# A change to a kernel

A Trainium2 kernel in Tile for eight cores. Each change is traced through the code before it is run; then its result is given, and at the end why.

## The inputs

From the reference program:

~~~python
kernel_name = 'mk_seq_postln_d1_jaxref_r8_7f1e28'
_drawn_inputs = setup_float32
def setup_float32(seed: int=0):
    np.random.seed(seed)
    _w = jnp.asarray
    def _L0_attn_setup():
        import jax, jax.numpy as jnp
        import numpy as np
        HIDDEN = 256
        N_HEADS = 16
        HEAD_DIM = HIDDEN // N_HEADS
        def rotate_half(x):
            x1, x2 = jnp.split(x, 2, axis=-1)
            return jnp.concatenate([-x2, x1], axis=-1)
        key = jax.random.key(0)
        k0, k1, k2, k3, k4 = jax.random.split(key, 5)
        B, S = (1, 256)
        scale = 1.0 / np.sqrt(HIDDEN)
        return {'hidden_states': jax.random.normal(k0, (B, S, HIDDEN), dtype=jnp.float32), 'Wq': jax.random.normal(k1, (HIDDEN, HIDDEN), dtype=jnp.float32) * scale, 'Wk': jax.random.normal(k2, (HIDDEN, HIDDEN), dtype=jnp.float32) * scale, 'Wv': jax.random.normal(k3, (HIDDEN, HIDDEN), dtype=jnp.float32) * scale, 'Wo': jax.random.normal(k4, (HIDDEN, HIDDEN), dtype=jnp.float32) * scale, 'gate': jnp.zeros((1, N_HEADS, 1, 1), dtype=jnp.float32)}
    _L0_attn_in = _L0_attn_setup()
    def _L0_ffn_setup():
        import jax, jax.numpy as jnp
        import numpy as np
        B, S, H = (2, 128, 256)
        E, K, F = (8, 2, 176)
        N_SHARED = 2
        FS = F * N_SHARED
        ROUTED_SCALE = 1.0
        def _swiglu_mlp(x, wg, wu, wd):
            return jax.nn.silu(x @ wg.T) * (x @ wu.T) @ wd.T
        key = jax.random.key(0)
        ks = jax.random.split(key, 8)
        def w(k, shape, fan_in):
            return jax.random.normal(k, shape, jnp.float32) * (1.0 / np.sqrt(fan_in))
        return {'hidden_states': jax.random.normal(ks[0], (B, S, H), jnp.float32), 'gate_weight': w(ks[1], (E, H), H), 'w_gate': w(ks[2], (E, F, H), H), 'w_up': w(ks[3], (E, F, H), H), 'w_down': w(ks[4], (E, H, F), F), 'sw_gate': w(ks[5], (FS, H), H), 'sw_up': w(ks[6], (FS, H), H), 'sw_down': w(ks[7], (H, FS), FS)}
    _L0_ffn_in = _L0_ffn_setup()
    _d = {'L0_attn_hidden_states': _L0_attn_in['hidden_states'], 'L0_attn_Wq': _L0_attn_in['Wq'], 'L0_attn_Wk': _L0_attn_in['Wk'], 'L0_attn_Wv': _L0_attn_in['Wv'], 'L0_attn_Wo': _L0_attn_in['Wo'], 'L0_attn_gate': _L0_attn_in['gate'], 'L0_ffn_gate_weight': _L0_ffn_in['gate_weight'], 'L0_ffn_w_gate': _L0_ffn_in['w_gate'], 'L0_ffn_w_up': _L0_ffn_in['w_up'], 'L0_ffn_w_down': _L0_ffn_in['w_down'], 'L0_ffn_sw_gate': _L0_ffn_in['sw_gate'], 'L0_ffn_sw_up': _L0_ffn_in['sw_up'], 'L0_ffn_sw_down': _L0_ffn_in['sw_down']}
    _x0 = _d['L0_attn_hidden_states']
    _d['L0_attn_hidden_states'] = jax.random.normal(jax.random.fold_in(jax.random.key(0), 1), (4, 512, 256), dtype=_x0.dtype)
    del _x0
    return _d
def setup_float32(seed=0):
    import zlib
    import numpy as np
    out = dict(_drawn_inputs(seed))
    spreads = {'L0_attn_gate': (0.0, 0.742)}
    factors = {}
    for name, (base, spread) in spreads.items():
        noise = np.random.default_rng([zlib.crc32(name.encode()), seed]).standard_normal(out[name].shape)
        drawn = base * np.exp(spread * noise) if base else spread * noise
        out[name] = jnp.asarray(drawn.astype(out[name].dtype))
    for name, factor in factors.items():
        out[name] = (out[name] * factor).astype(out[name].dtype)
    return out
def setup_inputs():
    return {k: jnp.asarray(v).astype(jnp.bfloat16) for k, v in setup_float32(0).items()}
~~~

## The kernel

This version passes the check below. Parts that the changes do not touch are left out, as marked.

~~~python
import numpy as np
import ml_dtypes
from concourse import bass, mybir
from concourse.libnrt import PhysicalAddress
from concourse.replica_groups import get_dma_mask_from_physical, logical_to_physical_core_id
BF = mybir.dt.bfloat16
F32 = mybir.dt.float32
AF = mybir.ActivationFunctionType
OP = mybir.AluOpType
ET = mybir.EngineType
NH, HD, H = 16, 16, 256
E, F, FS = 8, 176, 352
NT = 14
# ... lines 14 to 18 left out
def _constants():
    inv = 1.0 / 10000.0 ** (np.arange(0, H, 2, dtype=np.float32) / np.float32(H))
# ... lines 21 to 27 left out
            sel[(128 * j + p) // F, j, p] = 1.0
    return _bf(rope), _bf(sel.reshape(16, -1))
def kernel(tc, ins, outs):
    nc = tc.nc
    x = ins["L0_attn_hidden_states"]
    out = outs[0]
    rope_np, sel_np = _constants()
    rope_d = nc.inline_tensor(rope_np, name="rope_tab")
    sel_d = nc.inline_tensor(sel_np, name="sel_tab")
    PE, ACT, DVE = ET.PE, ET.Activation, ET.DVE
    U32 = mybir.dt.uint32
    with (
        tc.sbuf_pool(name="sb", bufs=1) as sb,
        tc.sbuf_pool(name="wk", bufs=2) as wk,
        tc.psum_pool(name="ps", bufs=2) as ps,
    ):
        def big(name, shape, dt=F32):
            return ps.tile(shape, dt, name=name, tag="s", bufs=2)
        def side_bank(name, shape, dt=F32):
            return ps.tile(shape, dt, name=name, tag="c", bufs=2)
        def acc_bank(name, shape, dt=F32):
            return ps.tile(shape, dt, name=name, tag="pv", bufs=1)
        def y_bank(name, shape, dt=F32):
            return ps.tile(shape, dt, name=name, tag="y", bufs=1)
        T = {}
        for name, shape in (
# ... lines 54 to 65 stand in the diff
            T[name] = sb.tile(shape, BF, name=name)
        xT, xo, rope, ident, hmask, warm, hm = (T[k] for k in ("xT", "xo", "rope", "ident", "hmask", "warm", "hm"))
        q_r, k_r, va, kf, qf, mblk = (T[k] for k in ("q_r", "k_r", "va", "kf", "qf", "mblk"))
        woT, gwT, wdT, t1, x1, yo, x1T, cwT, recv, sel, cwp = (
            T[k] for k in ("woT", "gwT", "wdT", "t1", "x1", "yo", "x1T", "cwT", "recv", "sel", "cwp")
        )
# ... lines 72 to 78 stand in the diff
        pvs = {}
        V = {}
        qh = {}
        raws = {}
        def start():
            nc.vector.memset(warm[:].bitcast(U32), 0)
            nc.vector.memset(hm[:], 1.0)
            nc.vector.memset(ident[:], 1.0)
            nc.scalar.dma_start(out=T["nWq"][:], in_=halves(ins["L0_attn_Wq"]))
            nc.scalar.dma_start(out=T["nWk"][:], in_=halves(ins["L0_attn_Wk"]))
            nc.scalar.activation(scr[:], warm[:, 0:1], AF.Exp)
            nc.gpsimd.affine_select(
                out=ident[:], in_=ident[:], pattern=[[-1, 128]], base=0, channel_multiplier=1,
                compare_op=OP.is_equal, fill=0.0,
            )
            nc.gpsimd.affine_select(
                out=hm[:], in_=hm[:], pattern=[[-HD, 8]], base=0, channel_multiplier=1, compare_op=OP.is_ge, fill=0.0
            )
            nc.gpsimd.affine_select(
                out=hm[:], in_=hm[:], pattern=[[HD, 8]], base=HD - 1, channel_multiplier=-1, compare_op=OP.is_ge, fill=0.0
            )
            for arm in tc.SwitchCoreId([ET.SP], n=128):
                o = (arm.logical % 2) * 256
                nc.sync.dma_start_transpose(out=xT[:, :, 0:256], in_=x[0, o : o + 256, :])
                nc.sync.dma_start(out=rope[:], in_=rope_d[:, :, o : o + 512])
                nc.sync.dma_start_transpose(out=xT[:, :, 256:512], in_=x[0, 256 - o : 512 - o, :])
                nc.sync.dma_start(out=xo[:], in_=halves(x[0, o : o + 256, :]))
            nc.gpsimd.dma_start(out=T["nWv"][:], in_=halves(ins["L0_attn_Wv"]))
            nc.gpsimd.dma_start(
                out=T["gt"][:], in_=ins["L0_attn_gate"].rearrange("a h b c -> (a b c) h").to_broadcast([128, NH])
            )
            nc.gpsimd.dma_start(out=T["gwn"][:], in_=ins["L0_ffn_gate_weight"][:, :])
            nc.gpsimd.dma_start(out=T["nWo"][:], in_=halves(ins["L0_attn_Wo"]))
            nc.vector.memset(sel[:].bitcast(U32), 0)
# ... lines 113 to 120 stand in the diff
            nc.gpsimd.dma_start(out=T["swdn"][:, :, 0:FS], in_=halves(ins["L0_ffn_sw_down"]))
            for hc in range(2):
                nc.sync.dma_start(
                    out=T["wdn"][:, hc],
                    in_=ins["L0_ffn_w_down"][:, hc * 128 : (hc + 1) * 128, :].rearrange("e p f -> p e f"),
                )
            nc.sync.dma_start_transpose(out=T["wTg"][:], in_=ins["L0_ffn_w_gate"].rearrange("e f h -> (e f) h"))
            nc.sync.dma_start_transpose(out=T["wTu"][:], in_=ins["L0_ffn_w_up"].rearrange("e f h -> (e f) h"))
            nc.sync.dma_start_transpose(out=T["wTsg"][:, :, 0:FS], in_=ins["L0_ffn_sw_gate"][:, :])
            nc.sync.dma_start_transpose(out=T["wTsu"][:, :, 0:FS], in_=ins["L0_ffn_sw_up"][:, :])
            for hc in range(2):
                nc.sync.dma_start_transpose(out=wdT[:, 0:11, hc * 128 : (hc + 1) * 128], in_=wd_flat[:, hc, :])
                nc.sync.dma_start_transpose(out=wdT[:, 11:14, hc * 128 : (hc + 1) * 128], in_=T["swdn"][:, hc, :])
            pwm = y_bank("pwm", [128, 256])
            for _ in range(10):
                nc.tensor.matmul(pwm[:], lhsT=warm[:, 0:128], rhs=warm[:], start=True, stop=True)
        def wtrans(k, eng, alloc):
            p = alloc("pw", [128, 2, H], BF)
            for oc in range(2):
                for hc in range(2):
                    nc.tensor.transpose(
                        p[:, hc, oc * 128 : (oc + 1) * 128], T["n" + k][:, oc, hc * 128 : (hc + 1) * 128], ident[:]
                    )
            eng(T["t" + k][:], p[:])
        def proj(wname, tok0, alloc):
            p = alloc("pq", [128, 2, 256])
            for dc in range(2):
                for hc in range(2):
                    nc.tensor.matmul(
                        p[:, dc, :], lhsT=T["t" + wname][:, hc, dc * 128 : (dc + 1) * 128],
                        rhs=xT[:, hc, tok0 : tok0 + 256], start=(hc == 0), stop=(hc == 1),
                    )
            raw = sb.tile([128, 2, 256], BF, name="raw%s%d" % (wname, tok0))
            nc.scalar.copy(raw[:], p[:])
            raws[wname, tok0] = raw
        def rot(wname, tok0, dst, dst0, dc):
            raw = raws[wname, tok0]
            a = wk.tile([128, 256], BF, name="ra")
            b = wk.tile([128, 256], BF, name="rb")
            nc.vector.tensor_tensor(out=a[:], in0=raw[:, dc, :], in1=rope[:, 0, tok0 : tok0 + 256], op=OP.mult)
            nc.vector.tensor_tensor(out=b[:], in0=raw[:, 1 - dc, :], in1=rope[:, 1, tok0 : tok0 + 256], op=OP.mult)
            nc.vector.tensor_tensor(
                out=dst[:, dc, dst0 : dst0 + 256], in0=a[:], in1=b[:], op=OP.add if dc else OP.subtract
            )
        def mask_q(qt, dc, h0=0, h1=8):
            if (qt, dc) not in qh:
                qh[qt, dc] = sb.tile([128, 8, 128], BF, name="qh%d%d" % (qt, dc))
            nc.vector.tensor_tensor(
                out=qh[qt, dc][:, h0:h1, :],
                in0=q_r[:, dc, qt * 128 : (qt + 1) * 128].unsqueeze(1).to_broadcast([128, h1 - h0, 128]),
                in1=hmask[:, h0:h1, :], op=OP.mult,
            )
        def values(t2, alloc):
            p = alloc("pv_", [128, 2, H])
            for i in range(2):
                tt = t2 * 2 + i
                for hc in range(2):
                    nc.tensor.matmul(
                        p[:, i, :], lhsT=xT[:, hc, tt * 128 : (tt + 1) * 128], rhs=T["tWv"][:, hc, :],
                        start=(hc == 0), stop=(hc == 1),
                    )
            nc.scalar.copy(va[:, t2 * 2 : t2 * 2 + 2, :, 0:HD], p[:].rearrange("p t (h d) -> p t h d", h=NH))
        sc, ex_ = {}, {}
        def scores(u):
            qt, j = divmod(u, 8)
            dc, h0 = j // 4, 2 * (j % 4)
            s = big("s", [128, 4, 2, 128])
            for kt in range(4):
                nc.tensor.matmul(
                    s[:, kt], lhsT=k_r[:, dc, kt * 128 : (kt + 1) * 128], rhs=qh[qt, dc][:, h0 : h0 + 2, :],
                    start=True, stop=True,
                )
            sc[u] = s
        def exps(u):
            e = wk.tile([128, 4, 2, 128], BF, name="e", bufs=4)
            nc.scalar.activation(e[:], sc.pop(u)[:], AF.Exp, scale=0.25)
            ex_[u] = e
        def pv_unit(u):
            qt, j = divmod(u, 8)
            e = ex_.pop(u)
            if qt not in pvs:
                pvs[qt] = (y_bank if qt else acc_bank)("pv%d" % qt, [128, NH, HD + 1])
            for hh in range(2):
# ... lines 204 to 210 stand in the diff
            for src, n in ((q_r, 256), (k_r, 512)):
                V["sq"][n] = sb.tile([128, 2, n], BF, name="sq%d" % n)
                nc.gpsimd.tensor_tensor(out=V["sq"][n][:], in0=src[:], in1=src[:], op=OP.mult)
        def check_norm():
            pn = side_bank("pn", [128, 6, 2, 8])
            for n, t0, nt in ((256, 0, 2), (512, 2, 4)):
                for t in range(nt):
                    for dc in range(2):
                        nc.tensor.matmul(
                            pn[:, t0 + t, dc, :], lhsT=V["sq"][n][:, dc, t * 128 : (t + 1) * 128], rhs=hm[:],
                            start=True, stop=True,
                        )
            V["nmax"] = sb.tile([128, 2], BF, name="nmax")
            for i, a in enumerate((pn[:, 0:2], pn[:, 2:6])):
                nc.vector.tensor_reduce(
                    V["nmax"][:, i : i + 1], a.rearrange("p t c h -> p (t c h)"), axis=mybir.AxisListType.X, op=OP.max
                )
        def check_flag():
            pf = side_bank("pf", [1, 2, 128])
            for i in range(2):
                nc.tensor.matmul(pf[:, i, :], lhsT=V["nmax"][:, i : i + 1], rhs=ident[:], start=True, stop=True)
            top = sb.tile([1, 2], F32, name="ntop")
            flag = sb.tile([1, 1], mybir.dt.int32, name="flag")
            nc.vector.tensor_reduce(top[:], pf[:], axis=mybir.AxisListType.X, op=OP.max)
            nc.vector.tensor_scalar(
                out=flag[:], in0=top[:, 0:1], scalar1=top[:, 1:2], scalar2=16.0 * LIM * LIM, op0=OP.mult, op1=OP.is_gt
            )
            V["flag"] = flag
        def exact_softmax(qt):
            if "reg" not in V:
                V["reg"] = nc.values_load(V["flag"][:], engines=(PE, ACT, DVE), min_val=0, max_val=1)
            with tc.If(V["reg"] != 0):
                mx = wk.tile([128, NH], BF, name="fmx")
                for h in range(NH):
                    s = side_bank("fs", [128, 512])
                    nc.tensor.matmul(
                        s[:], lhsT=qh[qt, h // 8][:, h % 8, :], rhs=k_r[:, h // 8, :], start=True, stop=True
                    )
                    nc.vector.tensor_reduce(mx[:, h : h + 1], s[:], axis=mybir.AxisListType.X, op=OP.max)
                pm = side_bank("fpm", [NH, 128], BF)
                nc.tensor.transpose(pm[:], mx[:], ident[:])
                neg = wk.tile([NH, 128], BF, name="fneg")
                nc.vector.memset(neg[:], -1.0)
                mb = wk.tile([NH, NH, 128], BF, name="fmb")
                nc.vector.tensor_tensor(
                    out=mb[:], in0=pm[:].unsqueeze(1).to_broadcast([NH, NH, 128]),
                    in1=ident[0:NH, 0:NH].unsqueeze(2).to_broadcast([NH, NH, 128]), op=OP.mult,
# ... lines 258 to 264 stand in the diff
                            s[:], lhsT=k_r[:, dc, kt * 128 : (kt + 1) * 128], rhs=qh[qt, dc][:, hh : hh + 4, :],
                            start=True, stop=False,
                        )
                        nc.tensor.matmul(s[:], lhsT=neg[:], rhs=mb[:, h0 : h0 + 4, :], start=False, stop=True)
                        e = wk.tile([128, 512], BF, name="fe")
                        nc.scalar.activation(e[:], s[:], AF.Exp, scale=0.25)
                        nc.tensor.matmul(
# ... lines 272 to 303 stand in the diff
                for dc in range(2):
# ... lines 305 to 311 stand in the diff
                        pm[:, dc, :], lhsT=T["kft"][:, tt, dc, :],
                        rhs=va[:, tt, dc * 8 : dc * 8 + 8, :].rearrange("p h e -> p (h e)"),
                        start=(tt == 0), stop=(tt == 3),
                    )
# ... lines 316 to 329 stand in the diff
                for hc in range(2):
                    nc.tensor.transpose(
                        p[:, hc, oc * 128 : (oc + 1) * 128], T["nWo"][:, oc, hc * 128 : (hc + 1) * 128], ident[:]
                    )
            for hc in range(2):
                nc.tensor.transpose(p[:, hc, H : H + 8], T["gwn"][:, hc * 128 : (hc + 1) * 128], ident[0:8, 0:8])
# ... lines 336 to 384 stand in the diff
            nc.vector.tensor_scalar(out=dst, in0=r, scalar1=mv[:, 0:1], scalar2=rs[:], op0=OP.subtract, op1=OP.mult)
        def attn_c(qt):
            po = (side_bank if qt else acc_bank)("po", [128, H])
            nc.tensor.matmul(po[:], lhsT=ident[:], rhs=xo[:, qt, :], start=True, stop=False)
            for dc in range(2):
                nc.tensor.matmul(po[:], lhsT=V["cT", qt][:, dc, :], rhs=woT[:, dc, :], start=False, stop=(dc == 1))
            ln_a(("l1", qt), po[:])
        def attn_d(qt):
            ln_b(("l1", qt), x1[:, qt, :])
        def router_a(qt):
            pt = side_bank("pxt", [128, 2, 128], BF)
            for hc in range(2):
                nc.tensor.transpose(pt[:, hc, :], x1[:, qt, hc * 128 : (hc + 1) * 128], ident[:])
            nc.vector.tensor_copy(x1T[:, qt], pt[:])
        def router_b(qt):
            pr = side_bank("pr", [128, 8])
            for hc in range(2):
                nc.tensor.matmul(pr[:], lhsT=x1T[:, qt, hc, :], rhs=gwT[:, hc, :], start=(hc == 0), stop=(hc == 1))
            t = {k: wk.tile([128, n], F32, name="rt_" + k) for k, n in
                 (("top", 8), ("lg", 8), ("th", 8), ("dn", 8), ("ex", 8), ("sel2", 8), ("zs", 1), ("nm", 1), ("den", 1))}
            nc.vector.tensor_copy(t["lg"][:], pr[:])
            nc.vector.max(out=t["top"][:], in_=t["lg"][:])
            nc.vector.tensor_scalar(out=t["nm"][:], in0=t["top"][:, 0:1], scalar1=-0.5, scalar2=None, op0=OP.mult)
            V["rt", qt] = t
        def router_exp(qt):
            t = V["rt", qt]
            nc.scalar.activation(t["th"][:], t["lg"][:], AF.Tanh, bias=t["nm"][:], scale=0.5)
        def router_w(qt):
            t = V["rt", qt]
            nc.vector.tensor_scalar(out=t["dn"][:], in0=t["th"][:], scalar1=-1.0, scalar2=1.0, op0=OP.mult, op1=OP.add)
            nc.vector.reciprocal(t["dn"][:], t["dn"][:])
            nc.vector.scalar_tensor_tensor(
                out=t["ex"][:], in0=t["th"][:], scalar=1.0, in1=t["dn"][:], op0=OP.add, op1=OP.mult,
                accum_out=t["zs"][:],
            )
            nc.vector.scalar_tensor_tensor(
                out=t["sel2"][:], in0=t["lg"][:], scalar=t["top"][:, 1:2], in1=t["ex"][:], op0=OP.is_ge, op1=OP.mult,
                accum_out=t["den"][:],
            )
            den = t["den"]
            nc.vector.scalar_tensor_tensor(out=den[:], in0=t["zs"][:], scalar=1e-20, in1=den[:], op0=OP.mult, op1=OP.add)
            nc.vector.reciprocal(den[:], den[:])
            nc.vector.tensor_scalar(out=cwp[:, qt, 0:8], in0=t["sel2"][:], scalar1=den[:], scalar2=None, op0=OP.mult)
        def router_t(qt):
            pc = side_bank("pcw", [128, 128], BF)
            nc.tensor.transpose(pc[:], cwp[:, qt, :], ident[:])
            nc.vector.tensor_copy(cwT[:, qt], pc[:])
        m = {}
        def units(u0):
            return min(4, NT - u0)
        def gate_up(qt, u0, part=None):
            n = units(u0)
            if ("p", qt, u0) not in m:
                m["p", qt, u0] = big("pgu", [128, 2, 4, 128])
            p = m["p", qt, u0]
            for ki, k in enumerate(("g", "u")):
                if part is not None and ki != part:
                    continue
                for i in range(n):
                    j = u0 + i
                    for hc in range(2):
                        lw = (
                            T["wT" + k][:, hc, j * 128 : (j + 1) * 128] if j < 11
                            else T["wTs" + k][:, hc, (j - 11) * 128 : (j - 10) * 128]
                        )
                        nc.tensor.matmul(p[:, ki, i, :], lhsT=lw, rhs=x1T[:, qt, hc, :], start=(hc == 0), stop=(hc == 1))
        def act_unit(qt, u0):
            n, p = units(u0), m["p", qt, u0]
            a = wk.tile([128, 4, 128], BF, name="ma", bufs=3)
            nc.scalar.activation(a[:, 0:n], p[:, 0, 0:n], AF.Silu)
            u = wk.tile([128, 4, 128], BF, name="mu", bufs=3)
            nc.scalar.copy(u[:, 0:n], p[:, 1, 0:n])
            m["au", qt, u0] = (a, u)
        def glu(qt, u0):
            n, (a, u) = units(u0), m["au", qt, u0]
            b = wk.tile([128, 4, 128], BF, name="mb", bufs=4)
            nc.vector.tensor_tensor(out=b[:, 0:n], in0=a[:, 0:n], in1=u[:, 0:n], op=OP.mult)
            m["b", qt, u0] = b
        def weight_b(qt, u0):
            pb = acc_bank("pb", [128, 4, 128])
            for i in range(min(4, 11 - u0)):
                nc.tensor.matmul(
                    pb[:, i, :], lhsT=sel[:, (u0 + i) * 128 : (u0 + i + 1) * 128], rhs=cwT[:, qt], start=True, stop=True
                )
            m["pb", qt, u0] = pb
        def weigh(qt, u0):
            n = min(4, 11 - u0)
            hT = wk.tile([128, 4, 128], BF, name="mh", bufs=3)
            nc.vector.tensor_tensor(
                out=hT[:, 0:n], in0=m["b", qt, u0][:, 0:n], in1=m["pb", qt, u0][:, 0:n], op=OP.mult
            )
            m["h", qt, u0] = hT
        def down(qt, u0, last=False):
            if ("py", qt) not in V:
                V["py", qt] = (side_bank if qt else y_bank)("py", [128, H])[:]
            py = V["py", qt]
            if u0 == 0:
                nc.tensor.matmul(py, lhsT=ident[:], rhs=x1[:, qt, :], start=True, stop=False)
            for i in range(units(u0)):
                j = u0 + i
                src = m["h" if j < 11 else "b", qt, u0]
                nc.tensor.matmul(py, lhsT=src[:, i, :], rhs=wdT[:, j, :], start=False, stop=(last and i == units(u0) - 1))
        with tc.manual_schedule(engines={ACT}):
            with tc.manual_schedule(engines={PE, DVE}):
                start()
                wtrans("Wq", nc.scalar.copy, big)
                wtrans("Wk", nc.vector.tensor_copy, big)
                proj("Wq", 0, side_bank)
                proj("Wk", 0, side_bank)
                wtrans("Wv", nc.scalar.copy, acc_bank)
                proj("Wk", 256, big)
                rot("Wq", 0, q_r, 0, 0)
                mask_q(0, 0, 0, 4)
                rot("Wk", 0, k_r, 0, 0)
                rot("Wk", 256, k_r, 256, 0)
                values(0, side_bank)
# ... lines 501 to 532 stand in the diff
                        scores(g + 1)
                    if g and g != 8:
                        pv_unit(g - 1)
                    if g in side:
# ... lines 537 to 602 stand in the diff
                    if qt == 1:
                        ln_a(("l2", 1), V["py", 1])
                        ln_b(("l2", 1), yo[:, 1, :])
                    nc.scalar.dma_start(out=outr[qt, :, 0, :], in_=yo[:, qt, :])
                    for arm in tc.SwitchCoreId([ET.Pool, ET.SP], n=256):
                        node = arm.pa.node_id
                        rank = arm.logical % 8
                        first = arm.logical - rank
                        phys = [logical_to_physical_core_id(first + r, node, trn_type="TRN2") for r in range(8)]
                        if rank:
                            pa = PhysicalAddress.from_phys(phys[0])
                            cc.remote_dma(
                                recv[:, qt, rank, :], yo[:, qt, :], remote_sem=cc.sems[qt], pid=pa.pnc, routing_id=pa.rid,
                                dma_engine_mask=get_dma_mask_from_physical(phys[rank], phys[0]),
                            )
                        else:
                            if qt == 0:
                                cc.wait_entry_barrier(synchronizes=[recv[:]])
                            n = sum(get_dma_mask_from_physical(p, phys[0]).bit_count() for p in phys[1:])
                            cc.wait_inc(cc.sems[qt], n, acquire=[recv[:, qt]])
                            nc.sync.dma_start(out=outr[qt, :, 1:8, :], in_=recv[:, qt, 1:8, :])
~~~

## The check

Each version is built for the chip and then run in the instruction-level simulator with its race detector on. The run must end, and the outputs must be finite and agree with the reference within bounds. A version can fail by a data race, a semaphore race, a deadlock, NaN or inf, wrong values, a read of memory that it has not written, or a refusal by the build. The simulator fills memory that was never written with NaN and refuses most reads of bytes that still belong to an earlier tile. Tile gives a tile its slot at its first write; tiles of one tag take their slots in the order in which the code first writes them, while other ready work may be reordered; a deadlock over slots is found when the kernel is built. The race detector takes semaphore waits and drains, with what follows from them, as order. Queue order serves between TensorE's matmuls and transposes, except in the row-tile case below; on another engine it does not order a compute instruction's write after an earlier compute instruction's read, whatever the distance. It also counts as data races, when nothing orders them, two engines on one PSUM bank and 32-partition quadrant, reads included; two matmuls from different row tiles of one tiling mode into one bank and quadrant; and two Pool instructions in which different Q7 cores both read or both write the same 16 partitions, the cores being counted from each operand's start partition. A wait on an engine's compute instruction covers its earlier compute instructions. Most reads of SBUF or PSUM bytes last written under another tensor's name are refused, padding included.

## Change 1, to the kernel above

~~~diff
--- before.py
+++ after.py
@@ -54,12 +54,12 @@
             ("xT", [128, 2, 512]), ("xo", [128, 2, H]), ("rope", [128, 2, 512]), ("ident", [128, 128]),
             ("hmask", [128, 8, 128]), ("warm", [128, 256]), ("hm", [128, 8]), ("gt", [128, NH]), ("gwn", [8, H]),
             ("sel", [128, 11 * 128]), ("swdn", [128, 2, 384]), ("wdn", [128, 2, E, F]),
-            ("va", [128, 4, NH, HD + 1]), ("cwp", [128, 2, 128]),
+            ("va", [128, 4, NH, HD + 2]), ("cwp", [128, 2, 128]),
             ("wTg", [128, 2, E * F]), ("wTu", [128, 2, E * F]), ("wTsg", [128, 2, 384]), ("wTsu", [128, 2, 384]),
             ("nWq", [128, 2, H]), ("nWk", [128, 2, H]), ("nWv", [128, 2, H]), ("nWo", [128, 2, H]),
             ("tWq", [128, 2, H]), ("tWk", [128, 2, H]), ("tWv", [128, 2, H]),
             ("q_r", [128, 2, 256]), ("k_r", [128, 2, 512]), ("kf", [128, 2, 512]), ("qf", [128, 2, 256]),
-            ("mblk", [128, 2, 136]), ("woT", [128, 2, H]), ("gwT", [128, 2, 8]), ("wdT", [128, NT, H]),
+            ("mblk", [128, 2, 144]), ("woT", [128, 2, H]), ("gwT", [128, 2, 8]), ("wdT", [128, NT, H]),
             ("kft", [128, 4, 2, 128]), ("t1", [128, 2, NH, HD]), ("x1", [128, 2, H]), ("yo", [128, 2, H]),
             ("x1T", [128, 2, 2, 128]), ("cwT", [128, 2, 128]), ("recv", [128, 2, 8, H]),
         ):
@@ -72,7 +72,7 @@
         scr = sb.tile([128, 1], F32, name="scr")
         cst = sb.tile([128, 8], F32, name="cst")
         gg = sb.tile([128, 2, NH], F32, name="gg")
-        ggr = sb.tile([128, 2, NH], F32, name="ggr")
+        ggr = sb.tile([128, NH], F32, name="ggr")
         def halves(a):
             return a.rearrange("(q p) c -> p q c", p=128)
         wd_flat = T["wdn"][:].rearrange("p c e f -> p c (e f)")
@@ -113,8 +113,9 @@
             nc.vector.memset(T["swdn"][:, :, FS:], 0.0)
             for k in ("wTsg", "wTsu"):
                 nc.vector.memset(T[k][:, :, FS:], 0.0)
-            nc.vector.memset(va[:, :, :, HD : HD + 1], 1.0)
-            nc.vector.memset(cst[:], -0.5)
+            nc.vector.memset(va[:, :, :, HD + 1 : HD + 2], 1.0)
+            nc.vector.memset(cst[:, 0:1], -0.5)
+            nc.vector.memset(cst[:, 1:2], 1e-5)
             nc.vector.memset(cwp[:], 0.0)
             nc.vector.tensor_copy(hmask[:], hm[:].unsqueeze(2).to_broadcast([128, 8, 128]))
             nc.gpsimd.dma_start(out=sel[0:16, :], in_=sel_d[:, :])
@@ -204,7 +205,7 @@
                 h = 2 * j + hh
                 for kt in range(4):
                     nc.tensor.matmul(
-                        pvs[qt][:, h, :], lhsT=e[:, kt, hh, :], rhs=va[:, kt, h, :], start=(kt == 0), stop=(kt == 3)
+                        pvs[qt][:, h, :], lhsT=e[:, kt, hh, :], rhs=va[:, kt, h, 0 : HD + 1], start=(kt == 0), stop=(kt == 3)
                     )
         def check_sq():
             V["sq"] = {}
@@ -258,7 +259,7 @@
                 )
                 for h0 in range(0, NH, 4):
                     dc, hh = h0 // 8, h0 % 8
-                    po = acc_bank("fpo", [4 * (HD + 1), 512])
+                    po = side_bank("fpo", [4 * (HD + 2), 512])
                     for kt in range(4):
                         s = side_bank("fs", [128, 512])
                         nc.tensor.matmul(
@@ -272,32 +273,29 @@
                             po[:], lhsT=va[:, kt, h0 : h0 + 4, :].rearrange("p h e -> p (h e)"), rhs=e[:],
                             start=(kt == 0), stop=(kt == 3),
                         )
-                    oT = wk.tile([4 * (HD + 1), 4, 128], BF, name="foT")
+                    oT = wk.tile([4 * (HD + 2), 4, 128], BF, name="foT")
                     nc.vector.tensor_copy(oT[:].rearrange("p h t -> p (h t)"), po[:])
-                    pt = side_bank("fpt", [128, 4, 85], BF)
+                    pt = side_bank("fpt", [128, 4, 90], BF)
                     ptf = pt[:].rearrange("p h e -> p (h e)")
                     for h in range(4):
-                        nc.tensor.transpose(ptf[:, h * 68 : (h + 1) * 68], oT[:, h, :], ident[0:68, 0:68])
+                        nc.tensor.transpose(ptf[:, h * 72 : (h + 1) * 72], oT[:, h, :], ident[0:72, 0:72])
                     ra = wk.tile([128, 4], F32, name="fra")
                     nc.vector.reciprocal(ra[:], pt[:, :, HD])
-                    nc.vector.tensor_tensor(out=ra[:], in0=ra[:], in1=ggr[:, 1, h0 : h0 + 4], op=OP.mult)
                     nc.vector.tensor_tensor(
                         out=V["t2", qt][:, h0 : h0 + 4, :], in0=pt[:, :, 0:HD],
                         in1=ra[:].unsqueeze(2).to_broadcast([128, 4, HD]), op=OP.mult,
                     )
         fx = {}
-        def feats_exp():
-            for src, n in ((k_r, 512), (q_r, 256)):
-                fx[n] = sb.tile([128, 2, n], BF, name="fx%d" % n)
-                nc.scalar.activation(fx[n][:], src[:], AF.Exp)
+        def feats_exp(n):
+            fx[n] = sb.tile([128, 2, n], BF, name="fx%d" % n)
+            nc.scalar.activation(fx[n][:], (k_r if n == 512 else q_r)[:], AF.Exp)
         def feats_relu():
             for src, n in ((k_r, 512), (q_r, 256)):
                 fx["r", n] = sb.tile([128, 2, n], BF, name="rl%d" % n)
                 nc.vector.tensor_scalar(out=fx["r", n][:], in0=src[:], scalar1=0.0, scalar2=None, op0=OP.max)
-        def feats():
-            for dst, n in ((kf, 512), (qf, 256)):
-                nc.vector.tensor_scalar(out=fx[n][:], in0=fx[n][:], scalar1=1.0, scalar2=None, op0=OP.min)
-                nc.vector.tensor_tensor(out=dst[:], in0=fx[n][:], in1=fx["r", n][:], op=OP.add)
+        def feats(n):
+            nc.vector.tensor_scalar(out=fx[n][:], in0=fx[n][:], scalar1=1.0, scalar2=None, op0=OP.min)
+            nc.vector.tensor_tensor(out=(kf if n == 512 else qf)[:], in0=fx[n][:], in1=fx["r", n][:], op=OP.add)
         def memory_t(t0):
             pt = side_bank("pkf", [128, 2, 2, 128], BF)
             for i in range(2):
@@ -305,7 +303,7 @@
                     nc.tensor.transpose(pt[:, i, dc, :], kf[:, dc, (t0 + i) * 128 : (t0 + i + 1) * 128], ident[:])
             nc.vector.tensor_copy(T["kft"][:, t0 : t0 + 2], pt[:])
         def memory():
-            pm = side_bank("pm", [128, 2, 136])
+            pm = side_bank("pm", [128, 2, 144])
             for dc in range(2):
                 for tt in range(4):
                     nc.tensor.matmul(
@@ -316,14 +314,18 @@
             nc.vector.tensor_tensor(
                 out=mblk[:].rearrange("p c (h e) -> p c h e", h=8),
                 in0=pm[:].rearrange("p c (h e) -> p c h e", h=8),
-                in1=hmask[:, :, 0 : HD + 1].unsqueeze(1).to_broadcast([128, 2, 8, HD + 1]), op=OP.mult,
+                in1=hmask[:, :, 0 : HD + 2].unsqueeze(1).to_broadcast([128, 2, 8, HD + 2]), op=OP.mult,
             )
         def gates_exp():
             nc.scalar.activation(gg[:, 0, :], T["gt"][:], AF.Exp, scale=-1.0)
             nc.scalar.activation(gg[:, 1, :], T["gt"][:], AF.Exp, scale=1.0)
         def gates():
-            nc.vector.tensor_scalar(out=gg[:], in0=gg[:], scalar1=1.0, scalar2=None, op0=OP.add)
-            nc.vector.reciprocal(ggr[:], gg[:])
+            nc.vector.tensor_scalar(
+                out=va[:, :, :, HD], in0=gg[:, 1, :].unsqueeze(1).to_broadcast([128, 4, NH]), scalar1=1.0, scalar2=None,
+                op0=OP.add,
+            )
+            nc.vector.tensor_scalar(out=gg[:, 0, :], in0=gg[:, 0, :], scalar1=1.0, scalar2=None, op0=OP.add)
+            nc.vector.reciprocal(ggr[:], gg[:, 0, :])
         def prep_wo():
             p = side_bank("pwo", [128, 2, H + 8], BF)
             for oc in range(2):
@@ -336,49 +338,52 @@
             nc.vector.tensor_copy(woT[:], p[:, :, 0:H])
             nc.vector.tensor_copy(gwT[:], p[:, :, H : H + 8])
         def lin(qt):
-            pm = side_bank("pmo", [128, NH, HD + 1])
+            pm = side_bank("pmo", [128, NH, HD + 2])
             for dc in range(2):
                 nc.tensor.matmul(
                     pm[:, dc * 8 : dc * 8 + 8, :].rearrange("p h e -> p (h e)"),
                     lhsT=qf[:, dc, qt * 128 : (qt + 1) * 128], rhs=mblk[:, dc, :], start=True, stop=True,
                 )
             ra = wk.tile([128, NH], F32, name="ra0")
-            nc.vector.reciprocal(ra[:], pm[:, :, HD])
-            nc.vector.tensor_tensor(out=ra[:], in0=ra[:], in1=ggr[:, 0, :], op=OP.mult)
+            nc.vector.reciprocal(ra[:], pm[:, :, HD + 1])
+            nc.vector.tensor_tensor(out=ra[:], in0=ra[:], in1=ggr[:], op=OP.mult)
             nc.vector.tensor_tensor(
                 out=t1[:, qt], in0=pm[:, :, 0:HD], in1=ra[:].unsqueeze(2).to_broadcast([128, NH, HD]), op=OP.mult
             )
-        def attn_a(qt):
+        def attn_a(qt, h0=0, h1=NH):
             pv = pvs[qt]
-            ra = wk.tile([128, NH], F32, name="ra1")
-            nc.vector.reciprocal(ra[:], pv[:, :, HD])
-            nc.vector.tensor_tensor(out=ra[:], in0=ra[:], in1=ggr[:, 1, :], op=OP.mult)
-            t2 = wk.tile([128, NH, HD], BF, name="t2")
+            if ("t2", qt) not in V:
+                V["t2", qt] = wk.tile([128, NH, HD], BF, name="t2")
+            ra = wk.tile([128, NH], F32, name="ra1", bufs=3)
+            nc.vector.reciprocal(ra[:, h0:h1], pv[:, h0:h1, HD])
             nc.vector.tensor_tensor(
-                out=t2[:], in0=pv[:, :, 0:HD], in1=ra[:].unsqueeze(2).to_broadcast([128, NH, HD]), op=OP.mult
-            )
-            V["t2", qt] = t2
+                out=V["t2", qt][:, h0:h1, :], in0=pv[:, h0:h1, 0:HD],
+                in1=ra[:, h0:h1].unsqueeze(2).to_broadcast([128, h1 - h0, HD]), op=OP.mult,
+            )
         def attn_s(qt):
-            t2 = V["t2", qt]
-            cb = wk.tile([128, NH, HD], BF, name="cb")
-            nc.vector.tensor_tensor(out=cb[:], in0=t1[:, qt], in1=t2[:], op=OP.add)
-            V["cb", qt] = cb[:].rearrange("p h e -> p (h e)")
+            V["pct", qt] = side_bank("pct", [128, 2, 128])
+            for dc in range(2):
+                nc.tensor.matmul(
+                    V["pct", qt][:, dc, :], lhsT=t1[:, qt, dc * 8 : dc * 8 + 8, :], rhs=ident[:],
+                    start=(dc == 0), stop=False,
+                )
         def attn_b(qt):
-            pt = side_bank("pct", [128, 2, 128], BF)
+            cT = wk.tile([128, 2, 128], BF, name="cT")
             for dc in range(2):
-                nc.tensor.transpose(pt[:, dc, :], V["cb", qt][:, dc * 128 : (dc + 1) * 128], ident[:])
-            cT = wk.tile([128, 2, 128], BF, name="cT")
-            nc.vector.tensor_copy(cT[:], pt[:])
+                nc.tensor.matmul(
+                    V["pct", qt][:, dc, :], lhsT=V["t2", qt][:, dc * 8 : dc * 8 + 8, :], rhs=ident[:],
+                    start=False, stop=(dc == 1),
+                )
+            nc.vector.tensor_copy(cT[:], V["pct", qt][:])
             V["cT", qt] = cT
         def ln_a(key, r):
             st = wk.tile([128, 6], F32, name="st")
             mv = wk.tile([128, 2], F32, name="mv")
             nc.vector.bn_stats(st[:], r)
             nc.vector.bn_aggr(mv[:], st[:])
-            ve = wk.tile([128, 1], F32, name="ve")
             rs = wk.tile([128, 1], F32, name="rs")
-            nc.vector.tensor_scalar(out=ve[:], in0=mv[:, 1:2], scalar1=1e-5, scalar2=None, op0=OP.add)
-            nc.gpsimd.tensor_tensor(out=rs[:], in0=ve[:], in1=cst[:, 0:1], op=OP.pow)
+            nc.gpsimd.tensor_tensor(out=rs[:], in0=mv[:, 1:2], in1=cst[:, 1:2], op=OP.add)
+            nc.gpsimd.tensor_tensor(out=rs[:], in0=rs[:], in1=cst[:, 0:1], op=OP.pow)
             V[key] = (r, mv, rs)
         def ln_b(key, dst):
             r, mv, rs = V[key]
@@ -501,32 +506,31 @@
                 values(1, side_bank)
                 scores(0)
                 gates_exp()
+                gates()
                 mask_q(0, 0, 4, 8)
                 rot("Wq", 0, q_r, 0, 1)
                 rot("Wk", 0, k_r, 0, 1)
                 rot("Wk", 256, k_r, 256, 1)
                 mask_q(0, 1)
                 side = {
-                    1: lambda: (prep_wo(), check_sq()),
-                    2: feats_relu,
-                    3: feats,
-                    4: lambda: (memory_t(0), gates()),
-                    5: lambda: (memory_t(2), mask_q(1, 0)),
-                    6: lambda: (memory(), check_norm()),
-                    7: lambda: (check_flag(), lin(0)),
-                    8: lambda: (attn_a(0), mask_q(1, 1), exact_softmax(0), attn_s(0)),
-                    9: lambda: lin(1),
-                    10: lambda: attn_b(0),
-                    11: lambda: attn_c(0),
-                    12: lambda: attn_d(0),
-                    13: lambda: router_a(0),
-                    14: lambda: (router_b(0), gate_up(0, 0, 0)),
-                    15: lambda: gate_up(0, 0, 1),
+                    1: lambda: (prep_wo(), check_sq(), feats_exp(512), feats_relu()),
+                    2: lambda: feats(512),
+                    3: lambda: (check_norm(), memory_t(0), feats_exp(256)),
+                    4: lambda: (check_flag(), memory_t(2), feats(256)),
+                    5: lambda: (memory(), mask_q(1, 0)),
+                    6: lambda: lin(0),
+                    7: lambda: lin(1),
+                    8: lambda: (attn_a(0), exact_softmax(0)),
+                    9: lambda: (attn_s(0), attn_b(0), mask_q(1, 1)),
+                    10: lambda: attn_c(0),
+                    11: lambda: attn_d(0),
+                    12: lambda: router_a(0),
+                    13: lambda: router_b(0),
+                    14: lambda: (router_exp(0), router_w(0), gate_up(0, 0, 0)),
+                    15: lambda: (attn_a(1, 0, 14), router_t(0)),
                 }
                 for g in range(16):
                     exps(g)
-                    if g == 2:
-                        feats_exp()
                     if g == 8:
                         pv_unit(7)
                     if g + 1 < 16:
@@ -537,66 +541,65 @@
                         side[g]()
                     if g == 8:
                         nc.vector.tensor_copy(recv[0:1, 0, 0, 0:1], mblk[0:1, 0, 0:1])
-                router_exp(0)
                 pv_unit(15)
-                attn_a(1)
+                attn_a(1, 14, 16)
                 exact_softmax(1)
                 attn_s(1)
-                gate_up(0, 4)
+                gate_up(0, 0, 1)
+                attn_b(1)
                 act_unit(0, 0)
-                attn_b(1)
-                router_w(0)
+                gate_up(0, 4, 0)
+                attn_c(1)
+                gate_up(0, 4, 1)
                 act_unit(0, 4)
-                attn_c(1)
-                router_t(0)
+                glu(0, 0)
+                weight_b(0, 0)
+                weigh(0, 0)
                 gate_up(0, 8)
-                weight_b(0, 0)
-                glu(0, 0)
+                attn_d(1)
                 act_unit(0, 8)
-                weigh(0, 0)
-                attn_d(1)
                 glu(0, 4)
-                down(0, 0)
                 weight_b(0, 4)
+                router_a(1)
                 weigh(0, 4)
+                router_b(1)
+                router_exp(1)
                 gate_up(0, 12)
                 act_unit(0, 12)
-                router_a(1)
+                down(0, 0)
+                router_w(1)
                 glu(0, 8)
                 weight_b(0, 8)
-                down(0, 4)
-                router_b(1)
-                router_exp(1)
                 weigh(0, 8)
                 gate_up(1, 0)
-                router_w(1)
+                act_unit(1, 0)
+                down(0, 4)
+                router_t(1)
                 glu(0, 12)
-                act_unit(1, 0)
                 down(0, 12)
                 down(0, 8, True)
-                router_t(1)
                 gate_up(1, 4)
+                act_unit(1, 4)
+                glu(1, 0)
                 weight_b(1, 0)
-                glu(1, 0)
                 weigh(1, 0)
-                act_unit(1, 4)
                 ln_a(("l2", 0), V["py", 0])
                 gate_up(1, 8)
+                act_unit(1, 8)
                 glu(1, 4)
                 weight_b(1, 4)
+                weigh(1, 4)
                 down(1, 0)
-                weigh(1, 4)
+                gate_up(1, 12)
+                act_unit(1, 12)
                 ln_b(("l2", 0), yo[:, 0, :])
-                act_unit(1, 8)
-                gate_up(1, 12)
                 glu(1, 8)
                 weight_b(1, 8)
                 weigh(1, 8)
-                act_unit(1, 12)
                 down(1, 4)
                 glu(1, 12)
-                down(1, 8)
-                down(1, 12, True)
+                down(1, 12)
+                down(1, 8, True)
             outr = out[:, :, :].flatten_outer_dims().rearrange("(r q p) c -> q p r c", r=8, q=2)
             with tc.collective(replica_groups=[list(range(8))], shared_outs=[recv[:]], sems=2) as cc:
                 for qt in range(2):
~~~

### Trace

1. The diff, hunk by hunk.
- `va` goes to 18 columns per head, `mblk` to 144 columns, and `ggr` to `[128, NH]`.
- The memsets now write `va` column 17 and `cst` columns 0 and 1.
- `pv_unit` takes `va` columns 0:17.
- `exact_softmax`: `fpo` moves from tag "pv" to tag "c" with 72 rows, `fpt` is `[128,4,90]`, and the gate multiply is dropped.
- `feats_exp` and `feats` are split by `n`.
- `memory` and `lin` widen to 18. `gates` writes `va` column 16.
- `attn_a` takes a head range. `attn_s` and `attn_b` accumulate both terms in an fp32 `pct` in tag "c".
- `ln_a` does its add on Pool.
- The `side` table and the tail are reordered.

2. Who writes each byte of `va`? `values` writes 0:16 for token tiles 0 to 3. `gates` writes column 16 from `gg[:, 1, :]`, with in0 broadcast to [128,4,16] against an output of [128,4,16]. The memset writes column 17. `gates()` stands before the loop, the first `pv_unit` is at g=1, and `memory` is at g=5. All 18 columns are written before the first full read.

3. Is the gate arithmetic the same? Column 16 holds 1+exp(g). The PV sum in column 16 is therefore (sum e)(1+exp(g)), and its reciprocal is the old product of 1/sum with `ggr[:, 1]`. The bf16 rounding of that column is a fraction of a percent. `lin` now takes `pm[:, :, HD + 1]`, the plain feature sum, times `ggr` = 1/(1+exp(-g)). Both gates are kept.

4. Shapes in PSUM. `pm` is 2*144*4 = 1152 bytes, `pmo` is 16*18*4 = 1152, `pvs` is 16*17*4 = 1088, and `pct` is 1024. Each fits a 2 KiB bank. The `lin` output for eight heads is 144 columns, equal to `mblk[:, dc, :]`. `hmask[:, :, 0 : HD + 2]` takes 18 of 128 columns. SBUF growth is small.

5. The fallback branch. Head h sits in rows 18h of `po` and in column block h. Its transpose lands at 72h, so the wanted data starts at 72h+18h = 90h, which is `pt[:, h, 0]` of `[128,4,90]`. The last read column is 3*90+16 = 286, and 4*72 = 288 columns are written. Each transposed run starts at 144h bytes and has an even length, as the Trainium skill's PSUM page requires for 2-byte transposes. `fpo` is 72 by 512 fp32, exactly one bank.

6. Does `fpo` in tag "c" (two slots) deadlock with `fs`? First writes go fs0 then fpo, because the PV matmul follows the exp. fs0 takes slot A and fpo takes B. fs1 takes A after exp 0, and fs2, fs3 and fpt likewise. fpo frees B at the copy to `oT`, before fpt is read. No "c" tile is live across the branch: at g=8 `pmo` is consumed, and `pct` is written only after the branch. No cycle.

7. `pct` accumulation. `start=(dc == 0)` clears the bits of the whole bank over all four quadrants. The dc=1 matmul finds clear bits and overwrites. `attn_b` then adds to both halves. This is the first idiom on the Trainium skill's PSUM page: one `first_mm` in the bank and disjoint columns. `stop` is set only on the last matmul, and the page says `last_mm` has no effect on hardware. With ident as rhs, out[f, t] = t1[t, f] + t2[t, f], the transposed sum. It is fp32, and `cT` takes it as bf16.

8. Is the operand `lhsT=t1[:, qt, dc * 8 : dc * 8 + 8, :]` legal? It is [128, 8, 16], contiguous, 128 stationary columns, without the rearrange that `va` has in `exact_softmax`. The hardware layout takes several free dims. The Trainium skill does not say what the builder demands of `lhsT` rank. A small refusal risk remains open.

9. `attn_a(1, 0, 14)` at g=15 reads heads 0 to 13. `pv_unit(14)` is j=6 and finishes head 13, and it is written before the side call. `pv_unit(15)` then writes heads 14 and 15 in the same bank with `start`. That clears bits only, so the data of the others stays. Does DVE collide with PE? Both touch one tile, and Tile serializes same-bank pairs of two engines, so the PE write waits for the read. `attn_a(1, 14, 16)` fills the rest of `t2`, and its fresh `ra1` is used only over 14:16.

10. The `side` schedule. `k_r` and `q_r` are complete before the loop. feats_exp(512) and relu at 1, feats(512) at 2, memory_t at 3 and 4, feats_exp(256) at 3, feats(256) at 4, memory at 5, lin at 6 and 7. Every producer is ahead. `check_norm` at 3 follows `check_sq` at 1, and `check_flag` is at 4, ahead of the branch at 8. `mask_q(1, 0)` at 5 precedes scores(8) at g=7. `mask_q(1, 1)` at 9 precedes scores(12) at g=11.

11. Tag "s" in the tail. At g=14, pgu(0,0) takes the slot of score 14, whose exp is already issued. The order is (0,0) A, (0,4) B after exps(15), (0,8) A after act_unit(0,0), (0,12) B after act(0,4), (1,0) A after act(0,8), (1,4) B after act(0,12), (1,8) A after act(1,0), (1,12) B after act(1,4). Each release is written earlier.

12. Tags "pv", "y" and "c". po(0) takes "pv" after attn_a(0), and `attn_d(0)` frees it before weight_b(0,0). Each later `pb` follows the previous `weigh`. py(0) takes "y" after attn_a(1,14,16), and pvs[1] took it long after `pwm`. po(1) in "c" lives until attn_d(1), ahead of `pxt`. py(1) holds one "c" slot at the end, and no later "c" tile is written.

13. SBUF rings. "ma"/"mu" with 3 slots: act(0,12) needs glu(0,0), act(1,0) needs glu(0,4), act(1,4) needs glu(0,8), act(1,8) needs glu(0,12), act(1,12) needs glu(1,0). All are earlier. "mh" with 3: weigh(1,0) needs down(0,0), weigh(1,4) needs down(0,4), weigh(1,8) needs down(0,8). All are earlier. "mb" with 4: glu(1,8) follows down(0,8) and glu(1,12) follows down(0,12).

14. Down order: `down(qt, 12)` precedes `down(qt, 8, True)`. The start is at u0=0, and the stop is on the last matmul issued. Unit 8 uses h for j 8 to 10 and `b` for j=11, both ready.

15. `ln_a` on Pool: `rs` = variance + 1e-5, then pow with -0.5, all SBUF, [128,1], fp32. Both columns of `cst` are memset. The in-place pair starts at partition 0, so each Q7 core serves its own partitions in both, and Tile tracks the read-after-write. Dropping `ve` leaves no reader. `cb` and the old `ggr[:, 1]` likewise have no printed reader left.

16. Forecast. No race, slot cycle, unwritten read or changed value follows from the lines. The riskiest new access is the partial read of `pvs[1]` beside `pv_unit(15)`, which same-bank serialization and the completed heads 0 to 13 close. The remaining doubt is the three-dimensional `lhsT`. A pass is expected.

Verdict before the run: it passes the check (chance of passing: 85 in 100).

### Result

The version passed the check.

## Why change 1 passed

A near version deadlocked:

~~~text
concourse.bass_interp.DeadlockException: Deadlock detected!
Tile fs_1039 (needed by I-1037, BassTileConditionalBlock from kernel.py::242) is waiting for a slot of tag 'c' of pool 'ps' (bufs=2); only 1 of that tag's slots is held (by pct_1022), but this control-flow block can't start until as many are free as its body uses.
If the tiles on a line above must be live at the same time, raise bufs= for their tag or give some of them another tag.
Core 0, ins I-1233, InstTensorCopy from kernel.py::542 deadlocked waiting for instruction I-1037, BassTileConditionalBlock from kernel.py::242 to start in instruction I-1233
[cut]
~~~

From that version to this one (the hunks that bear on the fault; 4 others are left out):

~~~diff
--- before.py
+++ after.py
@@ -259,5 +260,5 @@
                 for h0 in range(0, NH, 4):
                     dc, hh = h0 // 8, h0 % 8
-                    po = acc_bank("fpo", [4 * (HD + 2), 512])
+                    po = side_bank("fpo", [4 * (HD + 2), 512])
                     for kt in range(4):
                         s = side_bank("fs", [128, 512])
@@ -520,6 +521,6 @@
                     6: lambda: lin(0),
                     7: lambda: lin(1),
-                    8: lambda: (attn_a(0), attn_s(0), exact_softmax(0)),
-                    9: lambda: (attn_b(0), mask_q(1, 1)),
+                    8: lambda: (attn_a(0), exact_softmax(0)),
+                    9: lambda: (attn_s(0), attn_b(0), mask_q(1, 1)),
                     10: lambda: attn_c(0),
                     11: lambda: attn_d(0),
@@ -527,5 +528,5 @@
                     13: lambda: router_b(0),
                     14: lambda: (router_exp(0), router_w(0), gate_up(0, 0, 0)),
-                    15: lambda: (attn_a(1, 0, 14), router_t(0), attn_s(1)),
+                    15: lambda: (attn_a(1, 0, 14), router_t(0)),
                 }
                 for g in range(16):
@@ -544,4 +545,5 @@
                 attn_a(1, 14, 16)
                 exact_softmax(1)
+                attn_s(1)
                 gate_up(0, 0, 1)
                 attn_b(1)
~~~

The place where it could most easily break is the `tc.If` block of `exact_softmax`, whose body needs slots of tag "c" (`bufs=2`). The message states the deciding rule: the block "can't start until as many are free as its body uses".

In the near version one slot was held "by pct_1022". There `attn_s`, which writes `pct` first, ran before the block: at entry 8 as `(attn_a(0), attn_s(0), exact_softmax(0))`, and at entry 15 through `attn_s(1)`. `pct` is released only by `nc.vector.tensor_copy(cT[:], V["pct", qt][:])` in `attn_b`, written after the block. The block waited for the slot and the copy waited behind the block: a cycle.

This version writes `exact_softmax(0)` at entry 8 and `attn_s(0), attn_b(0)` at entry 9, and in the tail `exact_softmax(1)` before `attn_s(1)`. At both branches the earlier "c" tiles (`pmo`, `pcw`) have their readers written before the block, so both slots can come free.

`fpo` now also takes tag "c". Its two slots serve one `fpo` and one `fs` at a time, and `fpt` follows after the last `fs` is read. Moving `fpo` off "pv" is not what the message names; what that alone does is not run.

The `pct` flags also hold: one `start=(dc == 0)`, disjoint columns.

On a chip. No chip run of this version is shown, and a pass in the simulator leaves that open.

The trace in hindsight. The forecast was right. Step 6 decided it: `pct` "is written only after the branch", so no "c" tile is held across it. It walked slots tile by tile and did not state that both "c" slots, which this block's body uses, must be free at its start; the conclusion is the same, since both can come free.

In step 6, "fpo frees B at the copy to `oT`, before fpt is read" is true, but with the last `fs` in A, `fpt` needs only A, so `fpt` does not turn on it.

The pass settles step 8's doubt: the build took the three-dimensional `lhsT`. The exps and `act_unit` orders of step 11 and the glu orders of step 13 rest on printed lines.

To carry over. When a change adds a PSUM tile near a Tile conditional, count the slots of each tag that the body uses and check that as many can come free before the block: where the body uses all of a tag's slots, no tile of that tag that is written before the block and not used in it may have its releasing read held behind the block, by data or by a fixed order such as that of `manual_schedule`.
